# A change to a kernel

A Trainium2 kernel in raw Bass. Each change is traced through the code before it is run; then its result is given, and at the end why.

## The reference

~~~python
import numpy as np
import jax
import jax.numpy as jnp
def _softmax(x, axis=-1):
    return jax.nn.softmax(x, axis=axis)
def _gelu(x):
    return jax.nn.gelu(x, approximate=True)
def _silu(x):
    return jax.nn.silu(x)
def _sigmoid(x):
    return jax.nn.sigmoid(x)
def _layernorm(x, axis=-1, eps=1e-05):
    m = jnp.mean(x, axis=axis, keepdims=True)
    v = jnp.var(x, axis=axis, keepdims=True)
    return (x - m) / jnp.sqrt(v + eps)
def _scatter_add(tgt, idx, src, axis=0):
    return tgt.at[idx].add(src)
def _segment_sum(src, seg, n):
    return jax.ops.segment_sum(src, seg, n)
kernel_name = 'mk_flamingo_gated_d1_seqx_r4_55e778'
def setup_inputs(seed: int=0):
    np.random.seed(seed)
    _w = jnp.asarray
    def _rec_inputs():
        import jax
        import jax.numpy as jnp
        _rk = jax.random.key(seed)
        x = -0.000125 + 0.9999 * jax.random.normal(jax.random.fold_in(_rk, 1), (4, 512, 512), jnp.float32)
        _lenS = 512 - jax.random.randint(jax.random.fold_in(_rk, 7), (4,), 0, max(1, 512 // 4) + 1, jnp.int32)
        _lenS2 = 512 - jax.random.randint(jax.random.fold_in(_rk, 8), (4,), 0, max(1, 512 // 4) + 1, jnp.int32)
        itok_BxS_13_99985 = jax.random.randint(jax.random.fold_in(_rk, 11), (4, 512), 13, 99986, jnp.int32)
        _ctx_2048P = jax.random.normal(jax.random.fold_in(_rk, 12), (4, 16, 512), jnp.float32)
        _ctx_2048c = jax.random.dirichlet(jax.random.fold_in(_rk, 512), 0.3 * jnp.ones((16,), jnp.float32), (4, 512))
        _ctx_2048t = jnp.einsum('bsk,bkd->bsd', _ctx_2048c, _ctx_2048P)
        _ctx_2048t = _ctx_2048t * jax.lax.rsqrt(jnp.mean(jnp.square(_ctx_2048t)) + 1e-12) * 0.953939
        ctx_2048 = 6.82029e-06 + 0.0200006 * (_ctx_2048t + 0.3 * jax.random.normal(jax.random.fold_in(_rk, 612), (4, 512, 512), jnp.float32))
        _g = jax.random.normal(jax.random.fold_in(_rk, 9001), (2, 1), jnp.float32)
        _g = jnp.sign(_g) * jnp.maximum(jnp.abs(_g), 1.0) + (_g == 0) * 1.0
        g_xattn = _g[0]
        g_ffn = _g[1]
        return (x, itok_BxS_13_99985, ctx_2048, g_xattn, g_ffn)
    x, itok_BxS_13_99985, ctx_2048, g_xattn, g_ffn = _rec_inputs()
    def _L0_xattn_setup():
        import jax, jax.numpy as jnp
        import numpy as np
        B, S, D = (4, 1024, 512)
        E = 4
        F = 2048 // E
        VOCAB = 25000
        key = jax.random.key(seed)
        k1, k2, k3, k4, k5 = jax.random.split(key, 5)
        hidden_states = jax.random.normal(k1, (B, S, D), dtype=jnp.float32)
        token_ids = jax.random.randint(k2, (B, S), 0, VOCAB, dtype=jnp.int64)
        Wg = jax.random.normal(k3, (E, F, D), dtype=jnp.float32) * 0.02
        Wu = jax.random.normal(k4, (E, F, D), dtype=jnp.float32) * 0.02
        Wd = jax.random.normal(k5, (E, D, F), dtype=jnp.float32) * 0.02
        return {'hidden_states': hidden_states, 'token_ids': token_ids, 'Wg': Wg, 'Wu': Wu, 'Wd': Wd}
    _L0_xattn_all = _L0_xattn_setup()
    _L0_xattn_in = {k: v for k, v in _L0_xattn_all.items() if k in ()}
    del _L0_xattn_all
    def _L0_ffn_setup():
        import jax, jax.numpy as jnp
        import numpy as np
        HIDDEN = 512
        INTER = 1408
        B, S = (2, 512)
        def _ternary(key, shape):
            return jax.random.randint(key, shape, -1, 2).astype(jnp.float32)
        key = jax.random.key(seed)
        ks = jax.random.split(key, 7)
        x = jax.random.normal(ks[0], (B, S, HIDDEN), dtype=jnp.float32)
        gate_w = _ternary(ks[1], (INTER, HIDDEN))
        up_w = _ternary(ks[2], (INTER, HIDDEN))
        down_w = _ternary(ks[3], (HIDDEN, INTER))
        gate_s = jax.random.uniform(ks[4], (INTER,), minval=0.01, maxval=0.1, dtype=jnp.float32)
        up_s = jax.random.uniform(ks[5], (INTER,), minval=0.01, maxval=0.1, dtype=jnp.float32)
        down_s = jax.random.uniform(ks[6], (HIDDEN,), minval=0.01, maxval=0.1, dtype=jnp.float32)
        return {'x': x, 'gate_w': gate_w, 'up_w': up_w, 'down_w': down_w, 'gate_s': gate_s, 'up_s': up_s, 'down_s': down_s}
    _L0_ffn_all = _L0_ffn_setup()
    _L0_ffn_in = {k: v for k, v in _L0_ffn_all.items() if k in ('gate_w', 'up_w', 'down_w', 'gate_s', 'up_s', 'down_s')}
    del _L0_ffn_all
    return {'x': x, 'itok_BxS_13_99985': itok_BxS_13_99985, 'ctx_2048': ctx_2048, 'g_xattn': g_xattn, 'g_ffn': g_ffn, 'L0_ffn_gate_w': _L0_ffn_in['gate_w'], 'L0_ffn_up_w': _L0_ffn_in['up_w'], 'L0_ffn_down_w': _L0_ffn_in['down_w'], 'L0_ffn_gate_s': _L0_ffn_in['gate_s'], 'L0_ffn_up_s': _L0_ffn_in['up_s'], 'L0_ffn_down_s': _L0_ffn_in['down_s']}
def reference(x, itok_BxS_13_99985, ctx_2048, g_xattn, g_ffn, L0_ffn_gate_w, L0_ffn_up_w, L0_ffn_down_w, L0_ffn_gate_s, L0_ffn_up_s, L0_ffn_down_s):
    import jax
    import jax.numpy as jnp
    def _L0_xattn_ref(hidden_states, token_ids, Wg, Wu, Wd):
        import jax, jax.numpy as jnp
        import numpy as np
        B, S, D = (4, 1024, 512)
        E = 4
        F = 2048 // E
        VOCAB = 25000
        tokens_per_expert = VOCAB // E
        tid = jnp.clip(token_ids, 0, VOCAB - 1)
        expert_ids = jnp.minimum(tid // tokens_per_expert, E - 1)
        out = jnp.zeros_like(hidden_states)
        for e in range(E):
            g = jax.nn.silu(jnp.einsum('bsd,fd->bsf', hidden_states, Wg[e]))
            u = jnp.einsum('bsd,fd->bsf', hidden_states, Wu[e])
            y = jnp.einsum('bsf,df->bsd', g * u, Wd[e])
            out = jnp.where((expert_ids == e)[..., None], y, out)
        return out
    def _L0_ffn_ref(x, gate_w, up_w, down_w, gate_s, up_s, down_s):
        import jax, jax.numpy as jnp
        import numpy as np
        HIDDEN = 512
        INTER = 1408
        B, S = (2, 512)
        def _ternary(key, shape):
            return jax.random.randint(key, shape, -1, 2).astype(jnp.float32)
        b, s, h = x.shape
        xf = x.reshape(b * s, h)
        g = jnp.einsum('th,ih->ti', xf, gate_w) * gate_s
        u = jnp.einsum('th,ih->ti', xf, up_w) * up_s
        hdn = jax.nn.silu(g) * u
        out = jnp.einsum('ti,hi->th', hdn, down_w) * down_s
        return out.reshape(b, s, -1)
    x = x + jnp.tanh(g_xattn[0]) * _L0_xattn_ref(_layernorm(x, axis=-1), itok_BxS_13_99985, ctx_2048, ctx_2048, ctx_2048)
    x = x + jnp.tanh(g_ffn[0]) * _L0_ffn_ref(_layernorm(x, axis=-1), L0_ffn_gate_w, L0_ffn_up_w, L0_ffn_down_w, L0_ffn_gate_s, L0_ffn_up_s, L0_ffn_down_s)
    return x
_drawn_inputs = setup_inputs
def setup_inputs(seed=0):
    import zlib
    import numpy as np
    out = dict(_drawn_inputs(seed))
    spreads = {}
    factors = {}
    for name, (base, spread) in spreads.items():
        noise = np.random.default_rng([zlib.crc32(name.encode()), seed]).standard_normal(out[name].shape)
        drawn = base * np.exp(spread * noise) if base else spread * noise
        out[name] = jnp.asarray(drawn.astype(out[name].dtype))
    for name, factor in factors.items():
        out[name] = (out[name] * factor).astype(out[name].dtype)
    return out
~~~

## The kernel

This version passes the check below. Parts that the changes do not touch are left out, as marked.

~~~python
from contextlib import ExitStack
import concourse.bass as bass
from concourse import mybir
from concourse.bass import ds
F32 = mybir.dt.float32
F32R = mybir.dt.float32r
FP16 = mybir.dt.float16
I32 = mybir.dt.int32
U32 = mybir.dt.uint32
ALU = mybir.AluOpType
ACT = mybir.ActivationFunctionType
AX = mybir.AxisListType.X
P = 128
TOKENS = 2048
D = 512
KC = D // P
EXPERTS = 4
VOCAB = 25000
PER_EXPERT = VOCAB // EXPERTS
TILES = TOKENS // P
STEPS = TILES + EXPERTS - 1
CT = TOKENS // P
INTER = 1408
IC = INTER // P
BLOCK = 4
BLOCKS = TILES // BLOCK
PIECE = INTER // 2
PIECES = 2 * KC * 2
RING = 6
ROWS = 8
POOL_LO = 6
POOL_LO_LATE = 14
RAWS = 4
EPS = 1e-5
LO_BITS = (1 << 12) - 1
PASSES = [(0, 0), (1, 0), (0, 1)]
CTX_WORDS = EXPERTS * KC * 2 * D
XBUF_WORDS = BLOCK * 2 * D
PREP_AT = {5: 0, 6: 1, 7: 2, 8: 3}
def ring_slot(k):
    return (k + 4) % RING
def row_slot(b, t):
    return (RING + BLOCK * b + t) % ROWS
def down_slot(c):
    return 2 + (c + 3) % 4
def build(nc, x, ids, ctxT, g_x, g_f, guT, dwT, gate_s, up_s, down_s, out):
    scratch = nc.dram_tensor("x1_rows", [2 * TOKENS + STEPS * P, D], F32).ap()
# ... lines 48 to 51 left out
    with ExitStack() as ctx:
        def sb(name, shape, dt):
            return ctx.enter_context(nc.sbuf_tensor(name, shape, dt))
        def psum(name):
            return ctx.enter_context(nc.psum_tensor(name, [P, D], F32))
        def sem(name):
            return ctx.enter_context(nc.semaphore(name))
        work_base = (nc.sbuf_base + 31) // 32 * 32
        work = sb("work", [P, CTX_WORDS + XBUF_WORDS], F32R)
        wgu_base = nc.sbuf_base
        wgu = sb("wgu", [P, 2 * KC, 2, INTER], F32R)
        raw_base = nc.sbuf_base
        raw = sb("raw", [P, RAWS, PIECE], F32)
# ... lines 65 to 84 left out
        tiles = sb("tiles", [1, 2, STEPS], I32)
# ... lines 86 to 97 left out
        def rt(name, shape, dt):
            count = 1
            for n in shape[1:]:
                count *= n
            at = route_at[0]
            route_at[0] = (at + count * (2 if dt == FP16 else 4) + 31) // 32 * 32
            assert route_at[0] <= wgu_base + wgu_bytes - ctx_in_bytes
            return nc.alloc_sbuf_tensor_at(name, shape, dt, offset=at)
        ids_i = rt("ids_i", [P, CT], I32)
        ids_f = rt("ids_f", [P, CT], F32)
        at_least = rt("at_least", [P, EXPERTS + 1, CT], F32)
# ... lines 109 to 113 left out
        tri = rt("tri", [P, P], FP16)
        ones16 = rt("ones16", [P, P], FP16)
        before = rt("before", [P, 2, EXPERTS], F32)
        pad_i = rt("pad_i", [P, EXPERTS], I32)
        pad = rt("pad", [P, EXPERTS], F32)
        pad_end = rt("pad_end", [P, EXPERTS], F32)
        end = rt("end", [P, EXPERTS], F32)
        small = [rt(f"small{n}", [P, EXPERTS], F32) for n in range(6)]
# ... lines 122 to 124 left out
        rank = rt("rank", [P, CT], F32)
        place_i = rt("place_i", [P, 2, CT], I32)
        low_i = rt("low_i", [P, 2, CT], I32)
        high_i = rt("high_i", [P, 2, CT], I32)
        low = rt("low", [P, 2, CT], F32)
        high = rt("high", [P, 2, CT], F32)
        iota_p = rt("iota_p", [P, P], F32)
        token = rt("token", [P, CT], F32)
        dump = rt("dump", [P, STEPS], F32)
        tile_at = rt("tile_at", [1, STEPS], F32)
        is_low = [rt(f"is_low{n}", [P, CT, P], FP16) for n in range(2)]
        is_high = rt("is_high", [P, CT, 3, STEPS], FP16)
        is_high2 = rt("is_high2", [P, CT, TILES], FP16)
        table = rt("table", [P, 3, STEPS], F32)
        empty = rt("empty", [P, 2, STEPS], F32)
        owner = rt("owner", [1, 4, STEPS], F32)
        bank = [psum(f"bank{n}") for n in range(8)]
        z_ps, y_ps, g_ps, u_ps = bank[0], bank[1], bank[0], bank[1]
        acc_ps = bank[2:6]
        xt_ps, ht_ps = bank[6], bank[7]
        def hslot(c):
            return hp[2 if c == IC - 1 else c % 2]
        def xbuf(b):
            base = CTX_WORDS - XBUF_WORDS * (b % 2)
            return work[:, ds(base, XBUF_WORDS)]
        def xpart(b, u, s):
            base = CTX_WORDS - XBUF_WORDS * (b % 2)
            return work[:, ds(base + (2 * u + s) * D, D)]
        def hpart(s, last=False):
            if last:
                return hp[0][:, s, :]
            return work[:, CTX_WORDS + (2 + s) * D:CTX_WORDS + (3 + s) * D]
        def ctx_w(e, c, s):
            return work[:, ds(e * (KC * 2 * D) + (c * 2 + s) * D, D)]
        def down_w(c, s):
            return work[:, (c * 2 + s) * D:(c * 2 + s + 1) * D]
        names = """ids_in small_in consts route_pe route_sb route_step tables_ready
            piece_landed piece_hi piece_lo down_hi down_lo x_landed stored rows_a rows_b
            bn_parts bn_mv var_ready rstd_ready xn_ready xt_done xhi_ready xlo_ready
            z_done y_done silu_ready h_ready ht_done hhi_ready hlo_ready u_done d_done rows_ready
            scaled gates_ready dsb_ready ctx_hi ctx_lo out_stored index_now held
            check_landed bits_done sums_done loose_step loose_ready loose_counted flag_ready
            acc_done oidx_ready table_loaded""".split()
        S = {n: sem(n) for n in names}
# ... lines 169 to 171 left out
        def hold(eng):
            eng.sem_inc(S["held"])
        def ctx_lo(eng, n):
            eng.wait_ge(S["ctx_hi"], n + 1)
            eng.tensor_tensor(ctx_w(n // KC, n % KC, 1), ctx_in[:, n // KC, n % KC, :],
                              ctx_w(n // KC, n % KC, 0).bitcast(F32), ALU.subtract)\
               .then_inc(S["ctx_lo"], 1)
        block = ctx.enter_context(nc.Block())
        @block.sync
        def _(sp):
            sp.dma_start(ids_i[:, :], ids).then_inc(S["ids_in"], 16)
            for e in range(EXPERTS):
                sp.dma_start(ctx_in[:, e], ctx_v[e]).then_inc(ctx_landed[e], 16)
            for s, src in enumerate((gate_s, up_s)):
                sp.dma_start(gs[:, s, :], src).then_inc(S["small_in"], 16)
            sp.wait_ge(S["table_loaded"], 1)
            for s, src in enumerate((g_x, g_f)):
                sp.dma_start(gg[:, s:s + 1], src.partition_broadcast(P)).then_inc(S["small_in"], 16)
            sp.dma_start(dsb[:, :], down_s.partition_broadcast(P)).then_inc(S["small_in"], 16)
            def piece_at(q):
                return sp.snap(q % RAWS), sp.snap(q // 2), sp.snap(q % 2), sp.snap(q - RAWS + 1), sp.snap(16 * q)
            def piece(at, row, half_):
                sp.dma_start(raw[:, ds(at, 1), :], gu_v[:, ds(row, 1), ds(half_, 1), :])\
                  .then_inc(S["piece_landed"], 16)
            for q in range(RAWS):
                if q:
                    sp.wait_ge(S["piece_landed"], 16 * q)
                piece(q % RAWS, q // 2, q % 2)
            def check_row(c):
                sp.dma_start(checked[:, ds(c % 2, 1), :], dw_v[ds(c, 1)].bitcast(I32)
                             .rearrange("c p h -> p c h")).then_inc(S["check_landed"], 16)
            check_row(0)
            sp.wait_ge(S["check_landed"], 16)
            check_row(1)
            def next_piece(q):
                *at, split, all_before = piece_at(q)
                sp.wait_ge(S["piece_landed"], all_before)
                hold(sp)
                sp.wait_ge(S["piece_lo"], split)
                hold(sp)
                piece(*at)
            with sp.Fori(RAWS, RAWS + IC - 2) as q:
                next_piece(q)
                c, c_before, c_checked = sp.snap(q - 2), sp.snap(16 * (q - 2)), sp.snap(q - 2)
                sp.wait_ge(S["check_landed"], c_before)
                hold(sp)
# ... lines 218 to 222 left out
            def load_rows(b):
                for half_, landed in enumerate((S["rows_a"], S["rows_b"])):
                    t = BLOCK * b + 2 * half_
                    at = row_slot(b, 2 * half_)
                    sp.dma_start(rows[:, at:at + 2, :], x1_v[:, t:t + 2, :]).then_inc(landed, 16)
                    if b == 0 and half_ == 0:
                        sp.wait_ge(S["stored"], 16 * 16)
            sp.wait_ge(S["stored"], 16 * (BLOCK + EXPERTS - 1))
            load_rows(0)
            for c in range(IC):
                if c < 4:
                    sp.wait_ge(S["stored"], 16 * (TILES + c))
                else:
                    sp.wait_ge(S["down_lo"], c - 3)
                sp.dma_start(rows[:, down_slot(c), :], dw_v[c]).then_inc(down_landed[c % 4], 16)
# ... lines 238 to 246 left out
        def _(pool):
            pool.memset(half[:, :], -0.5).then_inc(S["consts"], 1)
            pool.memset(ident[:, :], 0.0).then_inc(S["consts"], 1)
            pool.memset(ones16[:, :], 1.0).then_inc(S["consts"], 1)
            pool.wait_ge(S["consts"], 3)
            pool.affine_select(out=ident[:, :], in_=ident[:, :], compare_op=ALU.not_equal, fill=1.0,
                               base=0, pattern=[[-1, P]], channel_multiplier=1).then_inc(S["consts"], 1)
            pool.affine_select(out=tri[:, :], in_=ones16[:, :], compare_op=ALU.is_gt, fill=0.0,
                               base=0, pattern=[[1, P]], channel_multiplier=-1).then_inc(S["consts"], 1)
            exact = dict(allow_small_or_imprecise_dtypes=True)
            pool.iota(iota_p[:, :], pattern=[[1, P]], base=0, channel_multiplier=0, **exact)\
                .then_inc(S["consts"], 1)
            pool.iota(token[:, :], pattern=[[1, CT]], base=0, channel_multiplier=CT, **exact)\
                .then_inc(S["consts"], 1)
            pool.iota(dump[:, :], pattern=[[P, STEPS]], base=TOKENS, channel_multiplier=1, **exact)\
                .then_inc(S["consts"], 1)
            pool.iota(tile_at[:, :], pattern=[[P, STEPS]], base=0, channel_multiplier=0, **exact)\
                .then_inc(S["consts"], 1)
            pool.wait_ge(S["consts"], 9)
            def gather(at, index):
                pool.indirect_dma_start(
                    rows[:, at, :], None, x, bass.IndirectOffsetOnAxis(ap=index, axis=0))\
                    .then_inc(S["x_landed"], 16)
            def store(at, index):
                pool.indirect_dma_start(
                    scratch, bass.IndirectOffsetOnAxis(ap=index, axis=0), rows[:, at, :], None)\
                    .then_inc(S["stored"], 16)
            def inverse_std(m):
                pool.wait_ge(S["var_ready"], m + 1)
                pool.tensor_tensor(rstd[:, 0:1], ve[:, 0:1], half[:, :], ALU.pow)\
                    .then_inc(S["rstd_ready"], 1)
            def first_inverse_std(t):
                pool.wait_ge(S["var_ready"], STEPS + t + 2)
                pool.tensor_tensor(rstd[:, 1 + t:3 + t], ve[:, 1 + t:3 + t],
                                   half[:, :].to_broadcast([P, 2]), ALU.pow).then_inc(S["rstd_ready"], 2)
            pool.memset(low_bits, 0).then_inc(S["bits_done"], 1)
            for n in range(POOL_LO):
                ctx_lo(pool, n)
            pool.wait_ge(S["tables_ready"], 1)
            for k in range(5):
                if k:
                    pool.wait_ge(S["x_landed"], 16 * k)
                gather(ring_slot(k), gidx[:, k:k + 1])
                if k == 2:
                    for n in range(POOL_LO_LATE, EXPERTS * KC):
                        ctx_lo(pool, n)
                if k in (1, 2):
                    inverse_std(k - 1)
            inverse_std(2)
            inverse_std(3)
            pool.wait_ge(S["x_landed"], 16 * 5)
            gather(ring_slot(5), gidx[:, 5:6])
            pool.wait_ge(S["tables_ready"], 2)
            pool.wait_ge(S["rows_ready"], 1)
            store(ring_slot(0), sidx[:, 0:1])
            with pool.Fori(0, 2) as i:
                for j in range(RING):
                    k = 2 + RING * i + j
                    inverse_std(k + 2)
                    pool.wait_ge(S["x_landed"], 16 * (k + 4))
                    pool.tensor_copy(inow[:, 0:1], gidx[:, ds(k + 4, 1)]).then_inc(S["index_now"], 1)
                    pool.wait_ge(S["stored"], 16 * (k - 1))
# ... lines 309 to 315 left out
            for k in range(14, STEPS + 1):
                if k + 2 < STEPS:
                    inverse_std(k + 2)
                elif k < STEPS:
                    first_inverse_std(2 * (k + 2 - STEPS))
                if k + 4 < STEPS:
                    pool.wait_ge(S["stored"], 16 * (k - 1))
                    pool.wait_ge(S["x_landed"], 16 * (k + 4))
                    gather(ring_slot(k + 4), gidx[:, k + 4:k + 5])
                pool.wait_ge(S["stored"], 16 * (k - 1))
# ... lines 326 to 328 left out
            for b in range(BLOCKS):
# ... lines 330 to 332 left out
                for u in range(BLOCK):
# ... lines 334 to 341 left out
                    pool.indirect_dma_start(
                        out, bass.IndirectOffsetOnAxis(ap=oidx[:, BLOCK * b + t:BLOCK * b + t + 1], axis=0),
                        rows[:, row_slot(b, t), :], None).then_inc(done, 16)
        @block.scalar
        def _(act):
            act.wait_ge(S["consts"], 1)
            act.activation(gg[:, 0:1], half[:, :], ACT.Silu).then_inc(S["table_loaded"], 1)
            for e in range(EXPERTS):
# ... lines 350 to 354 left out
            def x_hi(m, b, u, turned=xt_ps):
                act.wait_ge(S["xt_done"], m + 1)
                act.activation(xpart(b, u, 0), turned[:, :], ACT.Copy).then_inc(S["xhi_ready"], 1)
            def h_hi(k, last=False):
                act.wait_ge(S["ht_done"], k + 1)
                act.activation(hpart(0, last), ht_ps[:, :], ACT.Copy).then_inc(S["hhi_ready"], 1)
            def silu(k):
                act.wait_ge(S["z_done"], k + 1)
                act.activation(sh[:, :], z_ps[:, :], ACT.Silu).then_inc(S["silu_ready"], 1)
            def piece_hi(q):
                act.wait_ge(S["piece_landed"], 16 * (q + 1))
                act.activation(wgu[:, ds(q // 2, 1), 0, ds(q % 2 * PIECE, PIECE)],
                               raw[:, ds(q % RAWS, 1), :], ACT.Copy).then_inc(S["piece_hi"], 1)
            def piece_sum(q):
                act.wait_ge(S["piece_lo"], q + 1)
                act.activation(junk[:, :], wgu[:, ds(q // 2, 1), 1, ds(q % 2 * PIECE, PIECE)].bitcast(F32),
                               ACT.Abs, accum_out=lo_sums[:, ds(q, 1)]).then_inc(S["sums_done"], 1)
# ... lines 372 to 387 left out
            x_hi(21, 0, 0, bank[4])
            act.wait_ge(S["y_done"], STEPS - 1)
            x_hi(22, 0, 1, bank[5])
            h_hi(18, last=True)
            def down_hi(c):
                act.wait_ge(down_landed[c % 4], 16 * (c // 4 + 1))
                act.activation(down_w(c, 0), rows[:, down_slot(c), :], ACT.Copy).then_inc(S["down_hi"], 1)
            def chunk(b, c):
                n = STEPS + IC * b + c
                act.wait_ge(S["z_done"], n + 1)
                act.wait_ge(S["hlo_ready"], n)
                act.activation(sh[:, :], g_ps[:, :], ACT.Silu, scale=gs[:, 0, c:c + 1])\
                   .then_inc(S["silu_ready"], 1)
                act.wait_ge(S["h_ready"], n + 1)
                act.activation(hslot(c)[:, 0, :], sh[:, :], ACT.Copy).then_inc(S["hhi_ready"], 1)
            def mlp_block(b, first=False, last=False):
                for c in range(IC):
                    chunk(b, c)
                    if first:
                        for d in range(3 * c, min(3 * c + 3, IC)):
                            down_hi(d)
                    if c - 1 in PREP_AT and not last:
                        t = PREP_AT[c - 1]
                        x_hi(STEPS + BLOCK * (b + 1) + t, b + 1, (t + 2) % BLOCK)
# ... lines 412 to 416 left out
        def _(dve):
            steps = [0]
            def then(ins):
                steps[0] += 1
                ins.then_inc(S["route_step"], 1)
                dve.wait_ge(S["route_step"], steps[0])
# ... lines 423 to 433 left out
            dve.tensor_tensor_scan(seen[:, :, :].rearrange("p e c -> p (e c)"), ones_f[:, :],
                                   of[:, :, :].rearrange("p e c -> p (e c)"), 0.0, ALU.mult, ALU.add)
            then(dve.tensor_reduce(here[:, :], of[:, :, :], AX, ALU.add))
            dve.tensor_copy(here16[:, :], here[:, :]).then_inc(S["route_sb"], 1)
            dve.wait_ge(S["route_pe"], 1)
            then(dve.tensor_copy(before[:, :, :].rearrange("p a e -> p (a e)"), bank[2][:, 0:2 * EXPERTS]))
            then(dve.tensor_scalar(pad_i[:, :], before[:, 1, :], float(P - 1), None, ALU.add))
            then(dve.tensor_scalar(pad_i[:, :], pad_i[:, :], -P, None, ALU.bitwise_and))
            then(dve.tensor_copy(pad[:, :], pad_i[:, :]))
            dve.tensor_tensor_scan(pad_end[:, :], ones_f[:, 0:EXPERTS], pad[:, :], 0.0, ALU.mult, ALU.add)
            then(dve.tensor_tensor_scan(end[:, :], ones_f[:, 0:EXPERTS], before[:, 1, :], 0.0,
                                        ALU.mult, ALU.add))
            pad_start, start, offset, prior, first, gap = small
            dve.tensor_tensor(pad_start[:, :], pad_end[:, :], pad[:, :], ALU.subtract)
            dve.tensor_tensor(start[:, :], end[:, :], before[:, 1, :], ALU.subtract)
            then(dve.tensor_tensor(prior[:, :], seen[:, :, CT - 1], here[:, :], ALU.subtract))
            dve.tensor_tensor(gap[:, :], pad_start[:, :], start[:, :], ALU.subtract)
            then(dve.tensor_tensor(offset[:, :], before[:, 0, :], pad_start[:, :], ALU.add))
            then(dve.scalar_tensor_tensor(out=first[:, :], in0=offset[:, :], scalar=-1.0,
                                          in1=prior[:, :], op0=ALU.add, op1=ALU.subtract))
            def by_token(a):
                return a[:, :].unsqueeze(2).to_broadcast([P, EXPERTS, CT])
            then(dve.tensor_tensor(pos[0][:, :, :], seen[:, :, :], by_token(first), ALU.add))
            dve.tensor_tensor(pos[1][:, :, :], pos[0][:, :, :], of[:, :, :], ALU.mult)
            then(dve.tensor_tensor(pos[2][:, :, :], of[:, :, :], by_token(gap), ALU.mult))
            dve.tensor_reduce(slot[:, :], pos[1][:, :, :].rearrange("p e c -> p c e"), AX, ALU.add)
            then(dve.tensor_reduce(shift[:, :], pos[2][:, :, :].rearrange("p e c -> p c e"), AX, ALU.add))
            dve.tensor_copy(place_i[:, 0, :], slot[:, :])
            then(dve.tensor_tensor(rank[:, :], slot[:, :], shift[:, :], ALU.subtract))
            then(dve.tensor_copy(place_i[:, 1, :], rank[:, :]))
            dve.tensor_scalar(low_i[:, :, :], place_i[:, :, :], P - 1, None, ALU.bitwise_and)
            then(dve.tensor_scalar(high_i[:, :, :], place_i[:, :, :], 7, None, ALU.logical_shift_right))
            dve.tensor_copy(low[:, :, :], low_i[:, :, :])
            then(dve.tensor_copy(high[:, :, :], high_i[:, :, :]))
            dve.wait_ge(S["consts"], 9)
            def per(a, n):
                return a.unsqueeze(2).to_broadcast([P, CT, n])
            def across(n):
                return iota_p[:, 0:n].unsqueeze(1).to_broadcast([P, CT, n])
            then(dve.tensor_tensor(is_high[:, :, 0, :], per(high[:, 0, :], STEPS), across(STEPS),
                                   ALU.is_equal))
            dve.tensor_tensor(is_high[:, :, 1, :], is_high[:, :, 0, :], per(token[:, :], STEPS), ALU.mult)
            dve.tensor_tensor(is_high[:, :, 2, :], is_high[:, :, 0, :], per(rank[:, :], STEPS), ALU.mult)
            for c in (slice(0, CT // 2), slice(CT // 2, CT)):
                dve.tensor_tensor(is_low[0][:, c, :], per(low[:, 0, :], P)[:, c, :], across(P)[:, c, :],
                                  ALU.is_equal).then_inc(S["route_sb"], 1)
            dve.tensor_scalar(owner[:, 0, :], tile_at[:, :], pad_end[0:1, 0:1], None, ALU.is_ge)
            then(dve.tensor_scalar(owner[:, 1, :], tile_at[:, :], pad_end[0:1, 1:2], None, ALU.is_ge))
            then(dve.tensor_tensor(owner[:, 0, :], owner[:, 0, :], owner[:, 1, :], ALU.add))
            then(dve.scalar_tensor_tensor(out=owner[:, 2, :], in0=tile_at[:, :],
                                          scalar=pad_end[0:1, 2:3], in1=owner[:, 0, :],
                                          op0=ALU.is_ge, op1=ALU.add))
            then(dve.tensor_scalar(owner[:, 3, :], tile_at[:, :], pad_end[0:1, 3:4], None, ALU.is_ge))
            dve.tensor_copy(tiles[:, :, :], owner[:, 2:4, :])
            dve.wait_ge(S["route_pe"], 2)
            dve.tensor_copy(gidx[:, :], bank[3][:, STEPS:2 * STEPS]).then_inc(S["tables_ready"], 1)
            then(dve.tensor_copy(table[:, :, :].rearrange("p a k -> p (a k)"), bank[3][:, 0:3 * STEPS]))
            then(dve.tensor_scalar(empty[:, 0, :], table[:, 0, :], -1.0, 1.0, ALU.mult, ALU.add))
            then(dve.tensor_tensor(empty[:, 1, :], empty[:, 0, :], dump[:, :], ALU.mult))
            dve.tensor_tensor(sidx[:, :], empty[:, 1, :], table[:, 2, :], ALU.add)\
               .then_inc(S["tables_ready"], 1)
            dve.tensor_tensor(is_low[1][:, :, :], per(low[:, 1, :], P), across(P), ALU.is_equal)
            then(dve.tensor_tensor(is_high2[:, :, :], per(high[:, 1, :], TILES), across(TILES),
                                   ALU.is_equal))
            dve.tensor_tensor(is_high2[:, :, :], is_high2[:, :, :], per(token[:, :], TILES), ALU.mult)\
               .then_inc(S["route_sb"], 1)
            def stats(m, at):
                dve.bn_stats(bn[:, 0, :], rows[:, ds(at, 1), :]).then_inc(S["bn_parts"], 1)
                dve.wait_ge(S["bn_parts"], m + 1)
                hold(dve)
                dve.bn_aggr(mv[:, 0, :], bn[:, 0, :]).then_inc(S["bn_mv"], 1)
                dve.wait_ge(S["bn_mv"], m + 1)
                dve.tensor_scalar(ve[:, 0:1], mv[:, 0, 1:2], EPS, None, ALU.add)\
                   .then_inc(S["var_ready"], 1)
            def norm(m, at):
                dve.wait_ge(S["rstd_ready"], m + 1)
                dve.wait_ge(S["xt_done"], m) if not isinstance(m, int) or m else None
                dve.tensor_scalar(xn[:, :], rows[:, ds(at, 1), :], mv[:, 0, 0:1], rstd[:, 0:1],
                                  ALU.subtract, ALU.mult).then_inc(S["xn_ready"], 1)
            def first_stats(t):
                m = STEPS + t
                for i in range(2):
                    dve.bn_stats(bn[:, i, :], rows[:, row_slot(0, t + i), :]).then_inc(S["bn_parts"], 1)
                for i in range(2):
                    dve.wait_ge(S["bn_parts"], m + i + 1)
                    dve.bn_aggr(mv[:, 1 + t + i, :], bn[:, i, :]).then_inc(S["bn_mv"], 1)
                dve.wait_ge(S["bn_mv"], m + 2)
                dve.tensor_scalar(ve[:, 1 + t:3 + t], mv[:, 1 + t:3 + t, 1], EPS, None, ALU.add)\
                   .then_inc(S["var_ready"], 2)
            def first_norm(t):
                m = STEPS + t
                dve.wait_ge(S["rstd_ready"], m + 1)
                if t:
                    dve.wait_ge(S["xt_done"], m - 1)
                dve.tensor_scalar((tmp, xn)[t % 2][:, :], rows[:, row_slot(0, t), :],
                                  mv[:, 1 + t, 0:1], rstd[:, 1 + t:2 + t],
                                  ALU.subtract, ALU.mult).then_inc(S["xn_ready"], 1)
            def x_lo(m, b, u, turned=xt_ps):
                dve.wait_ge(S["xhi_ready"], m + 1)
                dve.tensor_tensor(xpart(b, u, 1), turned[:, :], xpart(b, u, 0).bitcast(F32), ALU.subtract)\
                   .then_inc(S["xlo_ready"], 1)
            def landed(k):
                dve.wait_ge(S["x_landed"], 16 * (k + 1))
            def hidden(k):
                dve.wait_ge(S["silu_ready"], k + 1)
                dve.tensor_tensor(sh[:, :], z_ps[:, :], sh[:, :], ALU.mult).then_inc(S["h_ready"], 1)
            def h_lo(k, last=False):
                dve.wait_ge(S["hhi_ready"], k + 1)
                dve.tensor_tensor(hpart(1, last), ht_ps[:, :], hpart(0, last).bitcast(F32), ALU.subtract)\
                   .then_inc(S["hlo_ready"], 1)
            def update(k):
                at = ring_slot(k)
                dve.wait_ge(S["y_done"], k + 1)
                dve.scalar_tensor_tensor(out=rows[:, ds(at, 1), :], in0=y_ps[:, :].unsqueeze(1),
                                         scalar=tg[:, 0:1], in1=rows[:, ds(at, 1), :],
                                         op0=ALU.mult, op1=ALU.add).then_inc(S["rows_ready"], 1)
            def piece_lo(q):
                dve.wait_ge(S["piece_hi"], q + 1)
                at = ds(q % 2 * PIECE, PIECE)
                dve.tensor_tensor(wgu[:, ds(q // 2, 1), 1, at], raw[:, ds(q % RAWS, 1), :],
                                  wgu[:, ds(q // 2, 1), 0, at].bitcast(F32), ALU.subtract)\
                   .then_inc(S["piece_lo"], 1)
            def check(c):
                dve.wait_ge(S["check_landed"], 16 * (c + 1))
                dve.wait_ge(S["bits_done"], c + 1)
                dve.scalar_tensor_tensor(out=low_bits.unsqueeze(1), in0=checked[:, ds(c % 2, 1), :],
                                         scalar=LO_BITS, in1=low_bits.unsqueeze(1),
                                         op0=ALU.bitwise_and, op1=ALU.bitwise_or)\
                   .then_inc(S["bits_done"], 1)
            def step(k):
                h_lo(k - 1)
                norm(k + 1, ring_slot(k + 1))
                landed(k + 2)
                stats(k + 2, ring_slot(k + 2))
                piece_lo(k - 1)
                hidden(k)
                x_lo(k + 1, 0, 0)
                update(k - 1)
            dve.wait_ge(S["ctx_lo"], POOL_LO)
            landed(0)
            stats(0, ring_slot(0))
            ctx_lo(dve, 6)
            norm(0, ring_slot(0))
            ctx_lo(dve, 7)
            ctx_lo(dve, 8)
            x_lo(0, 0, 0)
            ctx_lo(dve, 9)
            ctx_lo(dve, 10)
            landed(1)
            stats(1, ring_slot(1))
            ctx_lo(dve, 11)
            norm(1, ring_slot(1))
            ctx_lo(dve, 12)
            ctx_lo(dve, 13)
            hidden(0)
            x_lo(1, 0, 0)
            landed(2)
            stats(2, ring_slot(2))
            with dve.Fori(1, IC + 1) as k:
                step(k)
                check(k - 1)
            dve.wait_ge(S["gates_ready"], 1)
            dve.tensor_scalar(dsb[:, :], dsb[:, :], tg[:, 1:2], None, ALU.mult).then_inc(S["dsb_ready"], 1)
            dve.wait_ge(S["route_pe"], 3)
            dve.tensor_copy(oidx[:, :], bank[4][:, 0:TILES]).then_inc(S["oidx_ready"], 1)
            dve.wait_ge(S["bits_done"], IC + 1)
            dve.tensor_reduce(loose[:, 1:2], low_bits, AX, ALU.max).then_inc(S["loose_step"], 1)
            with dve.Fori(IC + 1, PIECES + 1) as k:
                step(k)
            h_lo(16)
# ... lines 604 to 610 left out
            first_norm(1)
            dve.wait_ge(S["sums_done"], PIECES)
            dve.tensor_reduce(loose[:, 0:1], lo_sums[:, :], AX, ALU.add).then_inc(S["loose_step"], 1)
            update(16)
            dve.wait_ge(S["loose_step"], 2)
# ... lines 616 to 636 left out
            def down_lo(c):
                dve.wait_ge(S["down_hi"], c + 1)
                dve.tensor_tensor(down_w(c, 1), rows[:, down_slot(c), :], down_w(c, 0).bitcast(F32),
                                  ALU.subtract).then_inc(S["down_lo"], 1)
            def chunk(b, c):
                n = STEPS + IC * b + c
                dve.wait_ge(S["silu_ready"], n + 1)
                dve.wait_ge(S["u_done"], n - STEPS + 1)
                dve.scalar_tensor_tensor(out=sh[:, :], in0=u_ps[:, :], scalar=gs[:, 1, c:c + 1],
                                         in1=sh[:, :], op0=ALU.mult, op1=ALU.mult)\
                   .then_inc(S["h_ready"], 1)
                dve.wait_ge(S["hhi_ready"], n + 1)
                dve.tensor_tensor(hslot(c)[:, 1, :], sh[:, :],
                                  hslot(c)[:, 0, :].bitcast(F32), ALU.subtract)\
                   .then_inc(S["hlo_ready"], 1)
            def prepare(b, t):
                m = STEPS + BLOCK * b + t
                at = row_slot(b, t)
                if t == 0:
                    dve.wait_ge(S["rows_a"], 16 * (b + 1))
                if t == 2:
                    dve.wait_ge(S["rows_b"], 16 * (b + 1))
                stats(m, at)
                norm(m, at)
            def scale(b, u):
                n = BLOCK * b + u
                buf = (tmp, xn)[u % 2]
                dve.wait_ge(S["acc_done"], n + 1)
                if u >= 2:
                    dve.wait_ge(S["rows_ready"], STEPS + n - 1)
                dve.tensor_tensor(buf[:, :].unsqueeze(1), acc_ps[u][:, :].unsqueeze(1),
                                  dsb[:, :].unsqueeze(1), ALU.mult).then_inc(S["scaled"], 1)
            def add(b, u):
                at = row_slot(b, (u + 2) % BLOCK)
                dve.wait_ge(S["scaled"], BLOCK * (b + 1) + u + 1)
                dve.tensor_tensor(rows[:, ds(at, 1), :], rows[:, ds(at, 1), :],
                                  (tmp, xn)[u % 2][:, :].unsqueeze(1), ALU.add)\
                   .then_inc(S["rows_ready"], 1)
            def finish(b):
                dve.wait_ge(S["rows_ready"], STEPS + BLOCK * b)
                for u in range(0, BLOCK, 2):
                    scale(b, u)
                    scale(b, u + 1)
                    add(b, u)
                    add(b, u + 1)
# ... lines 682 to 693 left out
                    if c in PREP_AT and not last:
                        if PREP_AT[c] == 0:
                            dve.wait_ge(S["rows_ready"], STEPS + BLOCK * b)
                        prepare(b + 1, PREP_AT[c])
            dve.sem_inc(S["scaled"], BLOCK)
            mlp_block(0, first=True)
            with dve.Fori(1, BLOCKS - 1) as b:
                mlp_block(b)
            mlp_block(BLOCKS - 1, last=True)
            finish(BLOCKS - 1)
        @block.tensor
        def _(pe):
            pe.wait_ge(S["consts"], 9)
            pe.wait_ge(S["route_sb"], 1)
            pe.matmul(bank[2][:, 0:EXPERTS], tri[:, :], here16[:, :], start=True, stop=True)
            pe.matmul(bank[2][:, EXPERTS:2 * EXPERTS], ones16[:, :], here16[:, :], start=True, stop=True)\
              .then_inc(S["route_pe"], 1)
            for c in range(CT):
                if c % (CT // 2) == 0:
                    pe.wait_ge(S["route_sb"], 2 + c // (CT // 2))
                mm = pe.matmul(bank[3][:, 0:3 * STEPS], is_low[0][:, c, :],
                               is_high[:, c, :, :].rearrange("p a k -> p (a k)"),
                               start=c == 0, stop=c == CT - 1)
            mm.then_inc(S["route_pe"], 1)
            def first_turn_x(t):
                pe.wait_ge(S["xn_ready"], STEPS + t + 1)
                for c in range(KC):
                    mm = pe.transpose(bank[2 + t][:, c * P:(c + 1) * P],
                                      (tmp, xn)[t % 2][:, c * P:(c + 1) * P], ident[:, :])
                mm.then_inc(S["xt_done"], 1)
            def turn_x(m):
                pe.wait_ge(S["xn_ready"], m + 1)
                if not isinstance(m, int) or m:
                    pe.wait_ge(S["xlo_ready"], m)
                for c in range(KC):
                    mm = pe.transpose(xt_ps[:, c * P:(c + 1) * P], xn[:, c * P:(c + 1) * P], ident[:, :])
                mm.then_inc(S["xt_done"], 1)
            def expert_product(out_ps, part, e):
                last = len(PASSES) * KC - 1
                for n in range(last + 1):
                    (s, w), c = PASSES[n // KC], n % KC
                    mm = pe.matmul(out_ps[:, :], part(s)[:, c * P:(c + 1) * P], ctx_w(e, c, w),
                                   start=n == 0, stop=n == last)
                return mm
            def expert(k):
                return pe.value_load(tiles[0:1, 0, ds(k, 1)], min_val=0, max_val=EXPERTS - 1)
            def first_product(k, e=None):
                e = expert(k) if e is None else e
                expert_product(z_ps, lambda s: xpart(0, 0, s), e).then_inc(S["z_done"], 1)
            def turn_h(k):
                pe.wait_ge(S["h_ready"], k + 1)
                for c in range(KC):
                    mm = pe.transpose(ht_ps[:, c * P:(c + 1) * P], sh[:, c * P:(c + 1) * P], ident[:, :])
                mm.then_inc(S["ht_done"], 1)
            def second_product(k, tiles_done=1):
                expert_product(y_ps, lambda s: hpart(s, last=isinstance(k, int) and k == STEPS - 1),
                               expert(k)).then_inc(S["y_done"], tiles_done)
            def before_first(k):
                pe.wait_ge(S["xlo_ready"], k + 1)
            def before_second(k):
                pe.wait_ge(S["hlo_ready"], k + 1)
                if not isinstance(k, int) or k:
                    pe.wait_ge(S["rows_ready"], k)
            pe.wait_ge(S["route_sb"], 4)
            for c in range(CT):
                mm = pe.matmul(bank[4][:, 0:TILES], is_low[1][:, c, :], is_high2[:, c, :],
                               start=c == 0, stop=c == CT - 1)
            mm.then_inc(S["route_pe"], 1)
            pe.wait_ge(S["tables_ready"], 1)
            e_0 = expert(0)
            pe.wait_ge(S["ctx_lo"], pe.snap(KC * e_0 + KC))
            hold(pe)
            turn_x(0)
            before_first(0)
            first_product(0, e_0)
            turn_x(1)
            turn_h(0)
            pe.wait_ge(S["ctx_lo"], EXPERTS * KC)
            with pe.Fori(1, PIECES + 1) as k:
                before_first(k)
                first_product(k)
                turn_x(k + 1)
                before_second(k - 1)
                second_product(k - 1)
                turn_h(k)
            before_first(17)
            first_product(17)
            turn_x(18)
            before_second(16)
            second_product(16)
            turn_h(17)
            first_turn_x(0)
            first_turn_x(1)
            before_first(18)
            def last_tiles(empty):
                if empty:
                    pe.sem_inc(S["z_done"], 1)
                else:
                    first_product(18)
                before_second(17)
                pe.wait_ge(S["loose_ready"], 1)
                pe.matmul(ht_ps[0:1, 0:1], loose[:, 3:4], half[:, :], start=True, stop=True)\
                  .then_inc(S["loose_counted"], 1)
                second_product(17, 2 if empty else 1)
                first_turn_x(2)
                first_turn_x(3)
                pe.wait_ge(S["flag_ready"], 1)
                turn_h(18)
                if not empty:
                    before_second(18)
                    second_product(18)
            no_18 = pe.value_load(tiles[0:1, 1, STEPS - 1:STEPS], min_val=0, max_val=1)
            with pe.If(no_18 > 0):
                last_tiles(empty=True)
            with pe.Else():
                last_tiles(empty=False)
            def inner_product(out_ps, b, row, c, passes):
                last = len(passes) * KC - 1
                for n in range(last + 1):
                    (w, s), h = passes[n // KC], n % KC
                    moving = xbuf(b).rearrange("p (u s h j) -> p s h u j", u=BLOCK, s=2, h=KC)[:, s, h]
                    mm = pe.matmul(out_ps[:, :], wgu[:, row + h, w, c * P:(c + 1) * P], moving,
                                   start=n == 0, stop=n == last)
                return mm
            def down_product(b, c, passes):
                pe.wait_ge(S["hlo_ready"], STEPS + IC * b + c + 1)
                pe.wait_ge(S["down_lo"], c + 1)
                for u in range(BLOCK):
                    if c == 0:
                        pe.wait_ge(S["scaled"], BLOCK * b + u + 1)
                    for n, (w, s) in enumerate(passes):
                        mm = pe.matmul(acc_ps[u][:, :], hslot(c)[:, s, u * P:(u + 1) * P],
                                       down_w(c, w), start=c == 0 and n == 0,
                                       stop=c == IC - 1 and n == len(passes) - 1)
                    if c == IC - 1:
                        mm.then_inc(S["acc_done"], 1)
            def second_mlp(passes):
                with pe.Fori(0, BLOCKS) as b:
                    pe.wait_ge(S["xlo_ready"], STEPS + BLOCK * (b + 1))
                    for c in range(IC):
# ... lines 834 to 838 left out
                        pe.wait_ge(S["h_ready"], n)
                        inner_product(u_ps, b, KC, c, passes).then_inc(S["u_done"], 1)
                        if c - 1 in PREP_AT:
                            with pe.If(b < BLOCKS - 1):
# ... lines 843 to 855 left out
def kernel(x, itok_BxS_13_99985, ctx_2048, g_xattn, g_ffn, L0_ffn_gate_w, L0_ffn_up_w,
# ... lines 857 to 875 left out
    args = [nc.dram_tensor(n, a.shape, mybir.dt.from_np(a.dtype), kind="ExternalInput").ap()
            for n, a in arrays.items()]
    out = nc.dram_tensor("out", (TOKENS, D), F32, kind="ExternalOutput").ap()
# ... lines 879 to 882 left out
~~~

## The check

Each version is built for the chip and then run in the instruction-level simulator with its race detector on. The run must end, and the outputs must be finite and agree with the reference within bounds. A version can fail by a data race, a semaphore race, a deadlock, NaN or inf, wrong values, a read of memory that it has not written, or a refusal by the build. The simulator fills memory that was never written with NaN and refuses most reads of bytes that still belong to an earlier tile.

## Change 1, to the kernel above

~~~diff
--- before.py
+++ after.py
@@ -703,6 +703,10 @@
             finish(BLOCKS - 1)
         @block.tensor
         def _(pe):
+            def keep_warm(count):
+                for _ in range(count):
+                    pe.matmul(bank[5][:, :], ones16[:, :],
+                              is_low[1][:, 0:KC, :].rearrange("p c j -> p (c j)"), start=True, stop=True)
             pe.wait_ge(S["consts"], 9)
             pe.wait_ge(S["route_sb"], 1)
             pe.matmul(bank[2][:, 0:EXPERTS], tri[:, :], here16[:, :], start=True, stop=True)
@@ -745,9 +749,9 @@
                 for c in range(KC):
                     mm = pe.transpose(ht_ps[:, c * P:(c + 1) * P], sh[:, c * P:(c + 1) * P], ident[:, :])
                 mm.then_inc(S["ht_done"], 1)
-            def second_product(k, tiles_done=1):
+            def second_product(k, tiles_done=1, e=None):
                 expert_product(y_ps, lambda s: hpart(s, last=isinstance(k, int) and k == STEPS - 1),
-                               expert(k)).then_inc(S["y_done"], tiles_done)
+                               expert(k) if e is None else e).then_inc(S["y_done"], tiles_done)
             def before_first(k):
                 pe.wait_ge(S["xlo_ready"], k + 1)
             def before_second(k):
@@ -759,22 +763,30 @@
                 mm = pe.matmul(bank[4][:, 0:TILES], is_low[1][:, c, :], is_high2[:, c, :],
                                start=c == 0, stop=c == CT - 1)
             mm.then_inc(S["route_pe"], 1)
+            keep_warm(4)
             pe.wait_ge(S["tables_ready"], 1)
             e_0 = expert(0)
-            pe.wait_ge(S["ctx_lo"], pe.snap(KC * e_0 + KC))
+            e_0_split = pe.snap(KC * e_0 + KC)
+            turn_x(0)
+            keep_warm(3)
+            before_first(0)
+            pe.wait_ge(S["ctx_lo"], e_0_split)
             hold(pe)
-            turn_x(0)
-            before_first(0)
             first_product(0, e_0)
             turn_x(1)
+            keep_warm(2)
             turn_h(0)
+            keep_warm(2)
             pe.wait_ge(S["ctx_lo"], EXPERTS * KC)
+            w0 = pe.value_load(tiles[0:1, 0, 1:2], min_val=0, max_val=2**31-1)
+            w1 = pe.value_load(tiles[0:1, 0, 2:3], min_val=0, max_val=2**31-1)
             with pe.Fori(1, PIECES + 1) as k:
                 before_first(k)
-                first_product(k)
+                by = pe.snap(2 * (k - 1))
+                first_product(k, pe.snap((w1 >> by) & 3, min_val=0, max_val=3))
                 turn_x(k + 1)
                 before_second(k - 1)
-                second_product(k - 1)
+                second_product(k - 1, e=pe.snap((w0 >> by) & 3, min_val=0, max_val=3))
                 turn_h(k)
             before_first(17)
             first_product(17)
~~~

### Trace

1. The diff, hunk by hunk.
 - Hunk 1 adds `keep_warm(count)`. These are PE matmuls into `bank[5]` that read `ones16` and the first four columns of `is_low[1]`, with no increment.
 - Hunk 2 gives `second_product` an optional `e`.
 - Hunk 3 adds `keep_warm(4)`, `(3)`, `(2)`, `(2)` to the prologue.
 - It moves `turn_x(0)` and `before_first(0)` ahead of the `ctx_lo` wait, and takes the snap earlier.
 - It loads `w0` from `tiles[0:1, 0, 1:2]` and `w1` from `tiles[0:1, 0, 2:3]`. The loop's `expert(k)` and `expert(k - 1)` are replaced by `(w1 >> by) & 3` and `(w0 >> by) & 3`, with `by = 2 * (k - 1)`.

2. Shape and legality of the warm matmul. The stationary operand `ones16` is [128, 128] FP16. The moving operand `is_low[1][:, 0:4, :]` flattens to [128, 512] FP16. The output is [128, 512] fp32, which is 2 KiB and fills one bank, at the limit that the Trainium skill's page "PSUM — Partial Sum Buffer" gives. It uses `start=True, stop=True`, so nothing earlier accumulates into it. Legal.

3. Are the operands written before `keep_warm(4)`? `ones16` is a pool memset that counts in `consts`, and PE waits for `consts` 9. `is_low[1]` is written by DVE before the `is_high2` multiply that makes `route_sb` 4. A `then` wait lies between them on DVE, and PE waits for `route_sb` 4 before its `bank[4]` matmuls. Both are written.

4. Does anything else hold `bank[5]` at that time? `acc_ps` includes it, but `down_product` comes much later. `first_turn_x(3)` uses `bank[5]` inside `last_tiles`, and `x_hi(22, 0, 1, bank[5])` reads it after that. Routing uses `bank[2]`, `bank[3]` and `bank[4]`. PE matmuls complete in program order, so the warm writes are over before the transposes. No bank conflict appears.

5. Are `ones16` and `is_low[1]` overwritten while the later warm matmuls read them? `rt` places them below `wgu_base + wgu_bytes - ctx_in_bytes`, so they may share bytes with `wgu`. The starting value of `route_at` is left out. One `wgu` row is 2 * 1408 * 4 = 11264 bytes: hi halves at 0 and 2816, lo halves at 5632 and 8448. If the region starts at `wgu_base`, `ones16` lies a few KiB in, perhaps under piece 0's hi half.
 The first three warm groups precede or directly follow `turn_x(1)`, before `turn_h(0)`. The fourth follows `turn_h(0)`, so `ht_done` 1 does not cover it. DVE's `step(1)` starts with `h_lo(0)`, then reaches `piece_lo(0)`, which waits for `piece_hi` 1. Whether ACT's `piece_hi(0)` comes before or after `silu(1)`, which needs `z_done` 2 and hence all warm matmuls finished, is in left-out lines 372 to 387. This stays a possible race that the printed lines cannot settle.

6. Does moving `turn_x(0)` break an order? It waits for `xn_ready` 1. DVE's `norm(0)` comes after `ctx_lo(dve, 6)`, which depends on ACT's hi parts and the pool's six increments, and after `landed(0)`, which depends on the pool's first gather. `x_hi(0)` writes `xpart(0, 0, 0)` at word `CTX_WORDS`, beyond the context weights. `before_first(0)` waits for `xlo_ready` 1, produced by `x_lo(0, 0, 0)` from `xhi_ready` 1. None of these needs `first_product(0)`, so there is no cycle. `ctx_lo` is still waited for before `first_product(0, e_0)`, at 4 * e_0 + 4, and before the loop at 16.

7. Are the new value loads ordered after the writer? `dve.tensor_copy(tiles[:, :, :], owner[:, 2:4, :])` comes before `route_pe` 2 is awaited and before `tables_ready` is raised. The unchanged `expert(0)` reads the same tensor after `tables_ready` 1, and further `then` completions on DVE happen before PE reaches `w0`. By then PE has also waited for `xn_ready` and for `h_ready` 1 in `turn_h(0)`, so the bytes have been written.

8. What do those words contain? The code shifts them by `by` = 0, 2, ..., 42 or less, depending on PIECES. PIECES = 2 * 4 * 2 = 16, so k runs 1..16 and `by` runs 0..30. Sixteen two-bit fields fit one 32-bit word, so the reader expects `tiles[0, 0, 1]` to hold the experts of tiles 0..15 and `tiles[0, 0, 2]` those of tiles 1..16.
 The only writer printed is the copy from `owner[:, 2:4, :]`. `owner[:, 2, k]` is a sum of `is_ge` flags against `pad_end` 0, 1 and 2: one small number from 0 to 3 for tile k. No printed line shifts, scales or sums over tiles. The unchanged `expert(17)` and `expert(0)` also read `tiles` one entry per tile with `max_val=EXPERTS - 1`, which agrees with unpacked contents.

9. Does a second writer of `tiles` hide in the left-out lines? DVE's lines around the copy are printed from the scan through the tables, and the hunks touch only PE. The next left-out part of DVE starts at line 604, after the loop of `step`, too late for these loads.

10. The loop by hand. Let E(k) be the expert of tile k, so w0 = E(1) and w1 = E(2).
 - k = 1: `by` = 0. `first_product` uses E(2) where E(1) is needed. `second_product(0)` uses E(1) where E(0) is needed.
 - k = 2: `by` = 2. A number in 0..3 shifted right by 2 is 0, so both products use expert 0. E(2) and E(1) are needed.
 - k = 8: `by` = 14, both experts 0, where E(8) and E(7) are needed.
 - k = 16: `by` = 30, both 0, where E(16) and E(15) are needed.

11. Could expert 0 be right for these tiles? `itok` is drawn from 13 to 99985 and clipped to 24999. About three quarters of the tokens clip to the top id, and a sixteenth more fall in expert 3's own range, so about 81 % (some 1660 of 2048) belong to expert 3. Experts 0, 1 and 2 have about 128 tokens each, one or two tiles. From roughly tile 3 to 6 onward E(k) = 3. The loop gives expert 0 to tiles 2..16 in the first product and 1..15 in the second, so most rows take the wrong context weights.

12. Is the error large enough? Context entries are about 0.02 over 512 terms, so z is about 0.45 and the expert output a few hundredths or more, times tanh of a gate of at least 1 in magnitude (0.76 up). It changes x before the layernorm and the ternary MLP. Errors of percent size over most rows stand against a kernel that keeps hi and lo parts of every operand for near-fp32 accuracy. The values stay finite, since every expert's weights are loaded and `ctx_lo` 16 has been waited for.

13. Bounds and hangs. `& 3` keeps every index within four experts, and loaded words of 0..3 satisfy `max_val=2**31-1`. All increments of `z_done` and `y_done` are kept at one per call, so no wait is starved.

14. Forecast. The fault certain on every schedule is the unpacked `tiles` read as packed words, which gives finite wrong results. The possible race of the last `keep_warm(2)` with `piece_hi(0)` over the shared `wgu` bytes ranks below it, since its lines are not printed.

Verdict before the run: it gives wrong values (chance of passing: 3 in 100).

### Result

The version gave wrong values.

~~~text
output 0 (4, 512, 512): relative error 1.136e-01 (under 2e-2 is asked for); farthest at (3, 457, 73): 0.5593332648277283 for -2.369691848754883
~~~

## Trying a fix

Step 8 names the fault, and step 10 its effect: `tiles` entries 1 and 2 hold one expert each. The 1.136e-01 error on output 0, against 2e-2, fits expert 0's weights on most rows. The repair packs real words, each below `2**17`.

~~~diff
--- before.py
+++ after.py
@@ -485,4 +485,15 @@
                                           op0=ALU.is_ge, op1=ALU.add))
             then(dve.tensor_scalar(owner[:, 3, :], tile_at[:, :], pad_end[0:1, 3:4], None, ALU.is_ge))
+            dve.tensor_scalar(empty[0:1, 0, :], tile_at[:, :], 0.0, 0.5, ALU.mult, ALU.add)
+            then(dve.scalar_tensor_tensor(out=empty[0:1, 1, :], in0=owner[:, 1, :], scalar=-2.0,
+                                          in1=owner[:, 2, :], op0=ALU.mult, op1=ALU.add))
+            dve.tensor_tensor_scan(table[0:1, 0, 0:PIECES + 1], empty[0:1, 0, 0:PIECES + 1],
+                                   empty[0:1, 1, 0:PIECES + 1], 0.0, ALU.mult, ALU.add)
+            then(dve.tensor_tensor_scan(table[0:1, 1, 0:PIECES + 1], empty[0:1, 0, 0:PIECES + 1],
+                                        owner[:, 1, 0:PIECES + 1], 0.0, ALU.mult, ALU.add))
+            dve.tensor_scalar(owner[:, 2, 1:2], table[0:1, 0, PIECES:PIECES + 1], float(1 << PIECES),
+                              None, ALU.mult)
+            then(dve.tensor_scalar(owner[:, 2, 2:3], table[0:1, 1, PIECES:PIECES + 1],
+                                   float(1 << PIECES), None, ALU.mult))
             dve.tensor_copy(tiles[:, :, :], owner[:, 2:4, :])
             dve.wait_ge(S["route_pe"], 2)
@@ -783,9 +794,10 @@
             with pe.Fori(1, PIECES + 1) as k:
                 before_first(k)
-                by = pe.snap(2 * (k - 1))
-                first_product(k, pe.snap((w1 >> by) & 3, min_val=0, max_val=3))
+                def packed(at):
+                    return pe.snap(((w1 >> at) & 1) * 2 + ((w0 >> at) & 1), min_val=0, max_val=3)
+                first_product(k, packed(pe.snap(k)))
                 turn_x(k + 1)
                 before_second(k - 1)
-                second_product(k - 1, e=pe.snap((w0 >> by) & 3, min_val=0, max_val=3))
+                second_product(k - 1, e=packed(pe.snap(k - 1)))
                 turn_h(k)
             before_first(17)
~~~

Since `pad_end` never falls, `owner[:, 1, :]` is the expert's high bit. The scans by 0.5, scaled by 65536, put tile j's low and high bits at bit j of `w0` and `w1`, exactly in fp32. Entries 0 and 16 to 18 keep their experts. `empty` and `table` are borrowed before their own writes, so no space is added. The remaining risks are the sum of two register expressions and a left-out reader of entries 1 and 2. Chance of passing: 80 in 100.

The patched version passed the check.

The run confirms that the code builds with the summed register expression, and that words and decoding agree within the bounds; the patched version was not run on a chip. It cures the fault and keeps the packed loads and warm matmuls. It gives up two-bit fields, so each product decodes both words, and puts three more waits before the `gidx` copy. `max_val=2**31-1` could be tightened to 131071. Entries 1 and 2 no longer serve `expert`.

## Why change 1 failed

The deciding rule comes from the code: a reader must use the format that the writer stores. Before the change, `expert(k)` and `expert(k - 1)` read one entry per tile, as `tiles` is written, so the loop needed no packing step. The same arithmetic would give wrong results on a chip (not run).

The trace in hindsight. The forecast of the trace was right. Step 8 decided it by setting the shift and mask against the only printed writer of `tiles`, and step 10 ran the loop by hand. Recounted: `by` runs 0 to 30, and about 1664 of 2048 tokens are expected to fall to expert 3, in line with "some 1660". One side remark is inexact: step 13 says that all increments of `z_done` and `y_done` are kept at "one per call", but `second_product(17, 2 if empty else 1)` raises `y_done` by two when the last tile is empty. The change leaves that call as it was, so the conclusion that no wait is starved is not affected. The result confirms step 12's judgement that the error exceeds the bound. Step 5's possible race over bytes shared with `wgu` rested on left-out lines. No race was reported, and the patched version keeps the same `keep_warm(2)` after `turn_h(0)` and passed with the race detector on. That settles nothing about a chip.

To carry over. When a change replaces per-entry index loads by shifts and masks of one loaded word, find the instruction that packs the word. Then decode the first, second and last trips from the stored values.
